# Staging of finished node blocks moved from the Vector queue to the Scalar queue in the main loop, with its own block counter and adjusted node-bound bookkeeping

A Trainium2 kernel in raw Bass, reviewed for correctness before it was run.

## The reference

~~~python
import numpy as np
import jax
import jax.numpy as jnp
def _softmax(x, axis=-1):
    return jax.nn.softmax(x, axis=axis)
def _gelu(x):
    return jax.nn.gelu(x, approximate=True)
def _silu(x):
    return jax.nn.silu(x)
def _sigmoid(x):
    return jax.nn.sigmoid(x)
def _layernorm(x, axis=-1, eps=1e-05):
    m = jnp.mean(x, axis=axis, keepdims=True)
    v = jnp.var(x, axis=axis, keepdims=True)
    return (x - m) / jnp.sqrt(v + eps)
def _scatter_add(tgt, idx, src, axis=0):
    return tgt.at[idx].add(src)
def _segment_sum(src, seg, n):
    return jax.ops.segment_sum(src, seg, n)
kernel_name = 'mk_gnn_resnorm_d1_gnn_r8_602edb'
def setup_inputs(seed: int=0):
    np.random.seed(seed)
    _w = jnp.asarray
    def _rec_inputs():
        import jax
        import jax.numpy as jnp
        _gk = jax.random.key(seed)
        x = -0.0003713 + 1 * jax.random.normal(jax.random.fold_in(_gk, 1), (6250, 128), jnp.float32)
        _s = jax.random.randint(jax.random.fold_in(_gk, 2), (50000,), 0, 6250, jnp.int32)
        _d = jax.random.randint(jax.random.fold_in(_gk, 3), (50000,), 0, 6250, jnp.int32)
        _loop = jnp.arange(6250, dtype=jnp.int32)
        src = jnp.concatenate([_s, _d, _loop])
        dst = jnp.concatenate([_d, _s, _loop])
        _o = jnp.argsort(dst, stable=True)
        src = src[_o]
        dst = dst[_o]
        edge_attr_64 = 0.000102155 + 1.00015 * jax.random.normal(jax.random.fold_in(_gk, 11), (106250, 64), jnp.float32)
        edge_weight = jax.random.uniform(jax.random.fold_in(_gk, 13), (106250,), jnp.float32, 0.0, 0.999999)
        return (x, src, dst, edge_attr_64, edge_weight)
    x, src, dst, edge_attr_64, edge_weight = _rec_inputs()
    def _L0_gnn_setup():
        import jax, jax.numpy as jnp
        import numpy as np
        N_NODES = 12500
        N_EDGES = 62500
        IN_CH = 128
        EDGE_CH = 64
        def _glorot(key, shape):
            fan_in, fan_out = (shape[0], shape[1])
            lim = (6.0 / (fan_in + fan_out)) ** 0.5
            return jax.random.uniform(key, shape, jnp.float32, -lim, lim)
        key = jax.random.key(seed)
        ks = jax.random.split(key, 14)
        x = jax.random.normal(ks[0], (N_NODES, IN_CH), jnp.float32)
        edge_index = jax.random.randint(ks[1], (2, N_EDGES), 0, N_NODES, jnp.int64)
        edge_attr = jax.random.normal(ks[2], (N_EDGES, EDGE_CH), jnp.float32)
        timestamps = jax.random.uniform(ks[3], (N_EDGES,), jnp.float32)
        We1 = _glorot(ks[4], (EDGE_CH, 2 * EDGE_CH))
        be1 = jnp.zeros((2 * EDGE_CH,), jnp.float32)
        We2 = _glorot(ks[5], (2 * EDGE_CH, IN_CH))
        be2 = jnp.zeros((IN_CH,), jnp.float32)
        Wt = _glorot(ks[6], (1, IN_CH))
        bt = jnp.zeros((IN_CH,), jnp.float32)
        Wn1 = _glorot(ks[7], (2 * IN_CH, IN_CH))
        bn1 = jnp.zeros((IN_CH,), jnp.float32)
        Wn2 = _glorot(ks[8], (IN_CH, IN_CH))
        bn2 = jnp.zeros((IN_CH,), jnp.float32)
        return {'x': x, 'edge_index': edge_index, 'edge_attr': edge_attr, 'timestamps': timestamps, 'We1': We1, 'be1': be1, 'We2': We2, 'be2': be2, 'Wt': Wt, 'bt': bt, 'Wn1': Wn1, 'bn1': bn1, 'Wn2': Wn2, 'bn2': bn2}
    _L0_gnn_all = _L0_gnn_setup()
    _L0_gnn_in = {k: v for k, v in _L0_gnn_all.items() if k in ('We1', 'be1', 'We2', 'be2', 'Wt', 'bt', 'Wn1', 'bn1', 'Wn2', 'bn2')}
    del _L0_gnn_all
    return {'x': x, 'src': src, 'dst': dst, 'edge_attr_64': edge_attr_64, 'edge_weight': edge_weight, 'L0_gnn_We1': _L0_gnn_in['We1'], 'L0_gnn_be1': _L0_gnn_in['be1'], 'L0_gnn_We2': _L0_gnn_in['We2'], 'L0_gnn_be2': _L0_gnn_in['be2'], 'L0_gnn_Wt': _L0_gnn_in['Wt'], 'L0_gnn_bt': _L0_gnn_in['bt'], 'L0_gnn_Wn1': _L0_gnn_in['Wn1'], 'L0_gnn_bn1': _L0_gnn_in['bn1'], 'L0_gnn_Wn2': _L0_gnn_in['Wn2'], 'L0_gnn_bn2': _L0_gnn_in['bn2']}
def reference(x, src, dst, edge_attr_64, edge_weight, L0_gnn_We1, L0_gnn_be1, L0_gnn_We2, L0_gnn_be2, L0_gnn_Wt, L0_gnn_bt, L0_gnn_Wn1, L0_gnn_bn1, L0_gnn_Wn2, L0_gnn_bn2):
    import jax
    import jax.numpy as jnp
    def _L0_gnn_ref(x, edge_index, edge_attr, timestamps, We1, be1, We2, be2, Wt, bt, Wn1, bn1, Wn2, bn2):
        import jax, jax.numpy as jnp
        import numpy as np
        N_NODES = 12500
        N_EDGES = 62500
        IN_CH = 128
        EDGE_CH = 64
        def _glorot(key, shape):
            fan_in, fan_out = (shape[0], shape[1])
            lim = (6.0 / (fan_in + fan_out)) ** 0.5
            return jax.random.uniform(key, shape, jnp.float32, -lim, lim)
        ts = timestamps[:, None]
        ef = jax.nn.relu(edge_attr @ We1 + be1) @ We2 + be2
        tw = jax.nn.sigmoid(ts @ Wt + bt)
        ef = ef * tw
        row, col = (edge_index[0], edge_index[1])
        combined = jnp.concatenate([x[row], ef], axis=1)
        msg = jax.nn.relu(combined @ Wn1 + bn1) @ Wn2 + bn2
        out = jax.ops.segment_sum(msg, col, num_segments=x.shape[0])
        return out + x
    edge_index = jnp.stack([src, dst])
    x = _layernorm(x + _L0_gnn_ref(x, edge_index, edge_attr_64, edge_weight, L0_gnn_We1, L0_gnn_be1, L0_gnn_We2, L0_gnn_be2, L0_gnn_Wt, L0_gnn_bt, L0_gnn_Wn1, L0_gnn_bn1, L0_gnn_Wn2, L0_gnn_bn2), axis=-1)
    return x
_drawn_inputs = setup_inputs
def setup_inputs(seed=0):
    import zlib
    import numpy as np
    out = dict(_drawn_inputs(seed))
    spreads = {'L0_gnn_be1': (0.0, 0.1),
     'L0_gnn_be2': (0.0, 0.1),
     'L0_gnn_bt': (0.0, 0.678),
     'L0_gnn_bn1': (0.0, 0.1),
     'L0_gnn_bn2': (0.0, 0.1)}
    factors = {'edge_weight': 8.0, 'L0_gnn_Wt': 7.903}
    for name, (base, spread) in spreads.items():
        noise = np.random.default_rng([zlib.crc32(name.encode()), seed]).standard_normal(out[name].shape)
        drawn = base * np.exp(spread * noise) if base else spread * noise
        out[name] = jnp.asarray(drawn.astype(out[name].dtype))
    for name, factor in factors.items():
        out[name] = (out[name] * factor).astype(out[name].dtype)
    return out
~~~

## The kernel before

This version passed the check below.

Parts that the change does not touch are left out, as marked.

~~~python
from contextlib import ExitStack
import concourse.bass as bass
from concourse import mybir
ALU = mybir.AluOpType
ACT = mybir.ActivationFunctionType
AX_X = mybir.AxisListType.X
F32 = mybir.dt.float32
BF16 = mybir.dt.bfloat16
I32 = mybir.dt.int32
DVE_ENGINE = mybir.EngineType.DVE
PE_ENGINE = mybir.EngineType.PE
ACT_ENGINE = mybir.EngineType.Activation
P = 128
TILES = 4
GE = TILES * P
SG = 4
SE = SG * GE
W = 64
EPS = 1e-5
NEWTON = 3
NEWTON_START = 0x5f375a86
RSTD_STEPS = 3 + 3 * NEWTON
BT = 4
XCH = 2
RING = 4
PAIR = 2
PE2 = PAIR * GE
EF_LAG, MSG_LAG, H_LAG, SUM_LAG, ADD_LAG, SUPER_LAG = 1, 2, 3, 3, 4, 6
RAW, RAW_BEFORE = 8, 4
ORDER = [0, 2, 1, 3]
SRC_AT = 7
PART = (6, PAIR * TILES - 6)
def gnn_kernel(nc, x, src, dst, edge_attr, edge_weight, We1, be1, We2, be2, Wt, bt, Wn1, bn1, Wn2, bn2, out):
    N, C = x.shape
    E, F = edge_attr.shape
    SUPERS = 1 + E // SE
    G = SUPERS * SG
    SHARED = SUPERS * SE - E
    PAIRS = G // PAIR
    BODY = 4
    SLOTS = PAIR * BODY
    TURNS = SUPERS // 2
    SPAN_TABLES = 4
    SUFFIX_STEPS = next(n for n in range(16) if 1 << n >= SUPERS)
    STEPS = PAIRS + SUPER_LAG - 1
    ROWS = [P, G - P]
    BN = BT * P
    FULL = N // BN
    LAST = N - FULL * BN
    BLOCKS = [(P, BT)] * FULL + [(LAST, 1)]
    CHUNKS = FULL // XCH
    JOBS = BLOCKS + [(P, BT)] * RAW_BEFORE
    ZERO = -(-(N + W) // len(BLOCKS))
# ... lines 54 to 56 left out
    table = nc.dram_tensor("node_table", (N, C), F32).ap()
    spans_dram = nc.dram_tensor("spans_dram", (G, 2), I32).ap()
    with ExitStack() as ctx:
        def sb(name, shape, dt=F32):
            return ctx.enter_context(nc.sbuf_tensor(name, shape, dt))
        def psum(name, shape):
            return ctx.enter_context(nc.psum_tensor(name, shape, F32))
        def sem(name):
            return ctx.enter_context(nc.semaphore(name))
# ... lines 66 to 168 left out
        class Room:
            def __init__(self, name, rows, n, at, free, bank, sums, counts, y, x_at):
                self.rows, self.bank, self.sums, self.counts, self.y, self.x_at = rows, bank, sums, counts, y, x_at
                self.at = at
# ... lines 173 to 190 left out
        table_blocks, table_last = by_block(table)
        def wait(eng, semaphore, value):
            if not (isinstance(value, int) and value <= 0):
                eng.wait_ge(semaphore, value)
# ... lines 195 to 215 left out
        def main_loop(eng, engine, step, finish, end, held):
# ... lines 217 to 229 left out
            with eng.Else():
                checked[engine] = True
                held.clear()
                held.update(before)
                for k in range(BODY):
                    step(1, k)
                    finish(1, k)
                held.clear()
                with eng.Fori(2, TURNS) as i:
                    for k in range(BODY):
                        step(i, k)
# ... lines 241 to 247 left out
        STAGE, TILE, Y, SCALE, ROWS_AT = 0, 1, 3, 0, 1
        def count_blocks(eng, name):
            blocks = eng.alloc_register(name)
            eng.reg_mov(blocks, 0)
            return blocks
        def lowest_of(engine, i):
            return nc.values_load(lowest[0:1, bass.ds(i * 2 - 2, 1)], engines=(engine,), min_val=0, max_val=N - 1)
        def finish_one(eng, blocks, low, work, last):
            b = eng.snap(blocks, min_val=0, max_val=FULL)
            with eng.If(low - b * BN >= BN):
                work(eng.snap(blocks, min_val=0, max_val=FULL - 1))
                if last:
                    eng.reg_add(blocks, blocks, 1)
        def widest_of(engine, m):
            return nc.values_load(widest[0:1, bass.ds(m, 1)], engines=(engine,), min_val=0, max_val=N - 1)
        def span_of(engine, g):
            return (nc.values_load(spans[0:1, bass.ds(g, 1), 0], engines=(engine,), min_val=0, max_val=N - 1),
                    nc.values_load(spans[0:1, bass.ds(g, 1), 1], engines=(engine,), min_val=0, max_val=N - 1))
        def least_of(engine, g):
            return nc.values_load_multi_w_load_instructions(
                spans[0:1, bass.ds(g, PAIR), 0], engines=(engine,), min_val=0, max_val=N - 1,
                skip_runtime_bounds_check_because="the least of the group's nodes, which the inputs bound")[1]
        def by_group(a):
            return [a[E - SE:E].rearrange("(g e) -> g e", e=GE),
# ... lines 272 to 281 left out
        N_WEIGHTS = len(loads_act) + len(loads_sp)
        @block.sync
        def _(sp):
# ... lines 285 to 287 left out
            def load_rows(tile, a, landed):
                last, first, second = by_group(a)
                for to, of in ((tile[0:SG, 0, :], last), (tile[SG:P, 0, :], first), (tile[0:ROWS[1], 1, :], second)):
                    sp.dma_start(to, of).then_inc(landed, 16)
            def load_edges(slot, start):
                sp.dma_start(ea[slot][:, :, :],
                             edge_attr[bass.ds(start, SE), :].rearrange("(g p j) f -> p g (j f)", p=P, j=TILES))\
                    .then_inc(ea_in[slot], 16)
            def load_weights_of(slot, start):
                sp.dma_start(ew[slot][:, :, :].rearrange("p g e -> p (g e)"),
                             edge_weight[bass.ds(start, SE)].rearrange("(a e) -> a e", a=1).to_broadcast([P, SE]))\
                    .then_inc(ew_in[slot], 16)
            def load_raw_e(n, a, b):
# ... lines 301 to 312 left out
            load_rows(dst_rows, dst, dst_in)
            for to, of in loads_sp:
                sp.dma_start(to, of).then_inc(weights_in, 16)
            for b, (rows, n) in enumerate(BLOCKS):
                sp.wait_ge(table_ready, b + 1)
# ... lines 318 to 327 left out
            sp.dma_start(spans[:, :, :], spans_dram.rearrange("(a g) k -> a g k", a=1)).then_inc(spans_in, 16)
            for to, of in loads_late:
                sp.dma_start(to, of).then_inc(late_in, 16)
            load_weights_of(1, 0)
            for m in range(2, SUPERS):
# ... lines 333 to 339 left out
        def _(pool):
# ... lines 341 to 347 left out
            def gather_rows(to, rows, index, landed):
                pool.indirect_dma_start(to, None, rows, bass.IndirectOffsetOnAxis(index, 0)).then_inc(landed, 16)
            for g in range(RAW):
                if g % 2 == 0 and g <= SG:
                    pool.wait_ge(raw_e_in[g // 2], 16)
                for t in range(TILES):
                    gather_rows(raw_rows[g][:, t * C:(t + 1) * C], x, raw_e[:, g, ORDER[t]:ORDER[t] + 1], raw_in[g])
            pool.wait_ge(src_e_ready, 2)
            wait_table(pool)
            for p in range(RAW // PAIR, PAIRS):
                if p >= RAW // PAIR + BODY:
                    pool.wait_ge(pre_ready, p - (BODY - 1))
                    pool.nop(nofuse=True)
                for q in range(PAIR):
                    for t in range(TILES):
                        if p < PAIRS - 1:
                            landed = gather_in[p % BODY][0 if q * TILES + t < PART[0] else 1]
                        else:
                            landed = last_gather_in[0 if q == 0 else 1 + t]
                        gather_rows(gathered[:, p % BODY * PAIR + q, t * C:(t + 1) * C], table,
                                    src_e[:, p * PAIR + q, t:t + 1], landed)
        @block.scalar
        def _(act):
            for to, of in loads_first:
                act.dma_start(to, of).then_inc(wn1_in, 16)
            for to, of in loads_act:
                act.dma_start(to, of).then_inc(weights_in, 16)
            act.wait_ge(zero_ready, 1)
            nc.scalar.activation(shift[:, 0:1], zero_c[:, :], ACT.Sigmoid).then_inc(full.y_done, 1)
            def zero_counts(b):
                at = slice(b * ZERO, min(N + W, (b + 1) * ZERO))
                nc.scalar.activation(counts[:, at], zero_c[:, :].to_broadcast([P, at.stop - at.start]), ACT.Copy)\
                    .then_inc(tables_zero, 1)
            for b, (rows, n) in enumerate(JOBS):
                act.wait_ge(xT_ps, b + 1)
                wait(act, table_ps, b - (RING - 1))
                nc.scalar.activation(xT[:, b % RING, 0:n, 0:rows],
                                     xT_banks[b % 2].rearrange("p (t n) -> p t n", t=BT)[:, 0:n, 0:rows],
                                     ACT.Copy).then_inc(xT_ready, 1)
                if b < len(BLOCKS):
                    zero_counts(b)
            act.wait_ge(weights_in, 16 * N_WEIGHTS)
            blocks = count_blocks(act, "act_blocks")
            def copy_sums(g, k):
                act.wait_ge(sum_ps, g + 1)
                nc.scalar.activation(found[:, k % BODY, :, 0, :], pair_sums, ACT.Copy).then_inc(sums_ready, 1)
            def copy_last_sums(q):
                act.wait_ge(sum_ps, PAIRS + q)
                nc.scalar.activation(found[:, (PAIRS - 1) % BODY, q, 0, :], last_sums[q], ACT.Copy)\
                    .then_inc(sums_ready, 1)
            def relu(at):
                return nc.scalar.activation(at, at, ACT.Relu)
            def last_step(at):
                act.wait_ge(last_pre, 1)
                relu(h[:, at, :]).then_inc(last_h, 1)
                copy_sums(PAIRS - 2, PAIRS - 2)
                for t in range(TILES):
                    act.wait_ge(last_pre, 2 + t)
                    relu(h[:, at + 1, t * C:(t + 1) * C]).then_inc(last_h, 1)
                    if t == TILES // 2 - 1:
                        copy_last_sums(0)
                copy_last_sums(1)
            def copy_raw(n):
                act.wait_ge(raw_xT_ps, n + 1)
                nc.scalar.activation(raw_xT, raw_bank, ACT.Copy).then_inc(raw_xT_ready, 1)
            def step(i, k):
                s = i * BODY + k
                if s >= PAIRS + 2:
                    if s == PAIRS + 2:
                        last_step((PAIRS - 1) % BODY * PAIR)
                    return
                if live(i, k, ADD_LAG):
                    copy_sums(s - ADD_LAG, k - ADD_LAG)
                if TILE < k <= TILE + BT // 2 and 1 <= i < TURNS:
                    if k == TILE + 1:
                        low["now"] = lowest_of(ACT_ENGINE, i)
                    finish_one(act, blocks, low["now"], lambda b: copy_tiles((k - TILE - 1) * 2), False)
                if live(i, k, H_LAG):
                    g = s - H_LAG
                    at = g % BODY * PAIR
                    act.wait_ge(pre_ready, g + 1)
                    relu(h[:, at:at + PAIR, :].rearrange("p q e -> p (q e)")).then_inc(h_ready, 1)
                if live(i, k, 0):
                    act.wait_ge(eaT_ps, s + 1)
                    nc.scalar.activation(eaT[:, k % 2, :], psT[:, :], ACT.Copy).then_inc(eaT_ready, 1)
                if s < RAW - RAW_BEFORE - 1:
                    copy_raw(s)
                if s == 0:
                    act.wait_ge(table_out[0], 16 * RING)
                    relu_h1(s)
                if s == 1:
                    act.wait_ge(table_out[1], 16 * RING)
                if live(i, k, 0):
                    if s < BODY:
                        for n in ([], [0], [1], [2, 3])[s]:
                            weigh(n)
                    else:
                        weigh(s)
                    if s:
                        relu_h1(s)
                if s == RAW - RAW_BEFORE - 2:
                    copy_raw(s + 1)
            def weigh(s):
                if s % 2 == 0:
                    act.wait_ge(ew_in[s // 2 % 2], s // BODY * 16 + 16)
                wait(act, efw_ready, s - 1)
                nc.scalar.activation(
                    tw[:, s % 2, :].rearrange("c (o i m) -> c o i m", o=2, i=2),
                    ew[s // 2 % 2][:, s % 2 * PAIR:(s % 2 + 1) * PAIR, :]
                    .rearrange("c q (p i o) -> c o i (q p)", i=2, o=2),
                    ACT.Sigmoid, bias=bt_c[:, :], scale=wt_c[:, :]).then_inc(tw_ready, 1)
            def relu_h1(s):
                act.wait_ge(h1_ps, s + 1)
                nc.scalar.activation(h1[:, s % 2, :], psH[:, :, :].rearrange("p r e -> p (r e)"), ACT.Relu,
                                     bias=be1_c[:, :]).then_inc(h1_ready, 1)
            def copy_tiles(t):
                nc.scalar.activation(y_rows[:, t:t + 2, :].rearrange("p t c -> p (t c)"), y_ps, ACT.Copy)\
                    .then_inc(y_copied, 1)
            def make_rows(room, b, tiles):
                act.wait_ge(room.shift_ready, b + 1)
                act.nop(nofuse=True)
                for t in tiles:
                    nc.scalar.activation(room.x_at(b, t, 1).rearrange("p a c -> p (a c)"), room.y[:, t, :],
                                         ACT.Identity, bias=shift[:, t:t + 1], scale=rstd[:, t:t + 1])\
                        .then_inc(room.y_done, 1)
            def make_block(b):
                make_rows(full, b, range(BT))
                store_block(b)
            def store_block(b):
                act.wait_ge(full.y_done, b * BT + (BT + full.free))
                act.dma_start(out_blocks[:, bass.ds(b, 1), :], x_sb[:, bass.ds(b, 1), :]).then_inc(y_out, 16)
            def finish(i, k):
                if k == ROWS_AT and 2 <= i <= TURNS:
                    finish_one(act, blocks, low["now"], make_block, True)
            low = {}
            straight_line(act, step, finish)
            b = act.snap(blocks, min_val=0, max_val=FULL)
            with act.If(b < FULL):
                b = act.snap(blocks, min_val=0, max_val=FULL - 1)
                make_rows(full, b, range(BT // 2))
                store_block(b)
                with act.If(b < FULL - 1):
                    with act.Fori(b + 1, FULL) as b:
                        make_block(b)
            act.wait_ge(y_out, 16 * (FULL + 1))
        @block.tensor
        def _(pe):
            def transpose_ids(a, b):
                rows = ids_f[0:ROWS[b], a, b, :].rearrange("g (p j) -> g j p", j=TILES)
                for q, j in enumerate(ORDER):
                    mm = nc.tensor.transpose(ids_banks[a][b][:, q * P:q * P + ROWS[b]], rows[:, j, :],
                                             ident[0:ROWS[b], 0:ROWS[b]])
                mm.then_inc((src_ps, dst_ps)[a], 1)
            def transpose_x(b):
                rows, n = JOBS[b]
                if b >= len(BLOCKS):
                    pe.wait_ge(raw_in[b - len(BLOCKS)], 16 * TILES)
                elif b % XCH == 0:
                    pe.wait_ge(x_in[b // XCH], 16)
                wait(pe, xT_ready, b - 1)
                of = x_sb[0:rows, b, :] if b < len(BLOCKS) else raw_rows[b - len(BLOCKS)]
                for q in range(n):
                    mm = nc.tensor.transpose(xT_banks[b % 2][:, q * P:q * P + rows],
                                             of[:, q * C:(q + 1) * C], ident[0:rows, 0:rows])
                mm.then_inc(xT_ps, 1)
            def multiply_x(b):
                rows, n = JOBS[b]
                pe.wait_ge(xT_ready, b + 1)
                wait(pe, table_ready, b - 3)
                for q in range(n):
                    mm = nc.tensor.matmul(table_banks[b % 4][0:rows, q * P:(q + 1) * P], xT[:, b % RING, q, 0:rows],
                                          wn1[:, 0, :], start=True, stop=True)
                mm.then_inc(table_ps, 1)
            pe.wait_ge(ident_ready, 2)
            for b in range(2):
                transpose_x(b)
# ... lines 524 to 536 left out
            pe.wait_ge(weights_in, 16 * N_WEIGHTS)
            blocks = count_blocks(pe, "pe_blocks")
            windows = pe.alloc_register("pe_windows")
            pe.reg_mov(windows, 0)
            def more_windows(m, s, k, wide):
                with pe.If(wide >= W):
                    wait(pe, efw_ready, upto(s - EF_LAG))
                    if isinstance(m, int) and m == SUPERS - 1:
                        pe.wait_ge(last_h, 1 + TILES)
# ... lines 546 to 560 left out
            def multiply_tile(rows, room, at, bank):
                nc.tensor.matmul(bank, room.sums[:, at], wn2[:, :], start=True, stop=False)
                return nc.tensor.matmul(bank, room.counts[:, at], bn2_all[:, :], start=False, stop=True)
            def node_tiles(b, t):
                if t == 0:
                    pe.wait_ge(staged, b * 2 + 2)
                    pe.nop(nofuse=True)
                for q in range(2):
# ... lines 569 to 579 left out
            def step(i, k):
# ... lines 581 to 583 left out
                raw = isinstance(i, int) and i == 0
                if k == TILE and not (isinstance(i, int) and not 1 <= i < TURNS):
                    low["now"] = lowest_of(PE_ENGINE, i)
                if raw and k == 3:
                    raw_product(3)
                    pe.wait_ge(late_in, 32)
                if live(i, k, 0):
                    wait(pe, eaT_ready, s)
                    if k % 2 == 0:
                        pe.wait_ge(ea_in[k // 2], i * 16 + 16)
# ... lines 594 to 608 left out
                if live(i, k, MSG_LAG):
# ... lines 610 to 615 left out
                    for q in range(PAIR):
                        for t in range(TILES):
                            of = slice((t * PAIR + q) * P, (t * PAIR + q + 1) * P)
                            mm = nc.tensor.matmul(psM[:, q, t * P:(t + 1) * P], efw[:, (k - MSG_LAG) % 2, of],
                                                  wn1[:, 1, :], start=True, stop=True)
                    mm.then_inc(msg_ps, 1)
# ... lines 622 to 673 left out
            def multiply_counts():
# ... lines 675 to 677 left out
                with pe.If(b < FULL):
                    b = pe.snap(blocks, min_val=0, max_val=FULL - 1)
                    pe.wait_ge(staged, b * 2 + 1)
                    pe.nop(nofuse=True)
                    for t in range(BT):
# ... lines 683 to 688 left out
            def raw_transposes(n):
                pe.wait_ge(raw_in[RAW_BEFORE + n], 16 * TILES)
                wait(pe, raw_ready, n)
                for q in range(TILES):
                    mm = nc.tensor.transpose(raw_bank[:, q * P:(q + 1) * P],
# ... lines 694 to 703 left out
            def finish_all(b):
                pe.wait_ge(staged, b * 2 + 2)
                pe.nop(nofuse=True)
                for q in range(BT):
# ... lines 708 to 710 left out
            def end():
                if checked[PE_ENGINE]:
                    multiply_counts()
                pe.wait_ge(last_pre, 1 + TILES)
                pe.wait_ge(acc_added, G)
                nc.tensor.matmul(last.bank[0:LAST, 0:C], sums[:, FULL * BN:N], wn2[:, :], start=False, stop=True)\
                    .then_inc(last.y_ps, 1)
                b = pe.snap(blocks, min_val=0, max_val=FULL)
                with pe.If(b < FULL):
                    b = pe.snap(blocks, min_val=0, max_val=FULL - 1)
                    pe.wait_ge(staged, b * 2 + 2)
                    pe.nop(nofuse=True)
                    for t in range(BT):
                        nc.tensor.matmul(end_banks[t], staged_sums[:, t * P:(t + 1) * P], wn2[:, :],
                                         start=False, stop=True).then_inc(end_ps if t < BT - 1 else full.y_ps, 1)
                    with pe.If(b < FULL - 1):
                        with pe.Fori(b + 1, FULL) as b:
# ... lines 728 to 731 left out
        def _(dve):
# ... lines 733 to 775 left out
            def ids_part(b):
# ... lines 777 to 790 left out
                if b == 14:
# ... lines 792 to 796 left out
                    nc.vector.memset(ids_f[0:1, 1, 0, 0:SHARED], -1.0).then_inc(dst_moved, 2)
            nc.vector.memset(sums[:, :], 0.0).then_inc(tables_zero, 1)
            nc.vector.memset(mean_var[:, :, :], 1.0).then_inc(mean_var_ready, 1)
            dve.wait_ge(wn1_in, 32)
# ... lines 801 to 825 left out
            def more_windows(m, s, wide):
                with dve.If(wide >= W):
                    dve.wait_ge(acc_added, upto(s - ADD_LAG) * PAIR)
                    if isinstance(s, int) and s > PAIRS + 1:
                        dve.wait_ge(last_counted, 2 * PAIR)
                    for q in range(SG):
                        lo, hi = span_of(DVE_ENGINE, m * SG + q)
                        with dve.If(hi - lo >= W):
# ... lines 834 to 838 left out
                            with dve.Fori(lo + W, hi + 1, W) as at:
# ... lines 840 to 846 left out
                                dve.wait_ge(more_hits, n)
                                add_at(counts, at, hits_more[:, :]).then_inc(more_counted, 1)
                                dve.wait_ge(more_sum, n)
                                add_at(sums, at, psE[:, 0, 0:W]).then_inc(more_added, 1)
                                dve.wait_ge(more_moved, n)
                                dve.wait_ge(more_counted, n)
                                dve.wait_ge(more_added, n)
            ahead = {}
            def make_pre(to, of, rows):
                return nc.vector.tensor_tensor(to, of, rows, ALU.add)
            def hot(g, k, q):
                find_hits(onehot[:, (k - MSG_LAG) % 2, q * TILES:(q + 1) * TILES, :],
                          dst_e[:, bass.ds(g * PAIR + q, 1), :].rearrange("p a t -> p (a t)")).then_inc(onehot_ready, 1)
            def hits(g, k):
                dve.wait_ge(onehot_ready, (g + 1) * PAIR)
# ... lines 862 to 886 left out
            def step(i, k):
# ... lines 888 to 897 left out
                if live(i, k, ADD_LAG):
                    g = s - ADD_LAG
                    lows = ahead.pop(k) if k in ahead else least_of(DVE_ENGINE, g * PAIR)
                    dve.wait_ge(sums_ready, g + 1)
                    wait(dve, acc_added, g * PAIR)
                    add_found(lows[0], (k - ADD_LAG) % BODY, 0).then_inc(acc_added, 1)
                if live(i, k, MSG_LAG):
                    g = s - MSG_LAG
                    if isinstance(g, int) and g == 0:
                        dve.wait_ge(dst_e_ready, 2)
                    hot(g, k, 0)
                if live(i, k, ADD_LAG):
                    g = s - ADD_LAG
                    dve.wait_ge(acc_added, g * PAIR + 1)
                    add_found(lows[1], (k - ADD_LAG) % BODY, 1).then_inc(acc_added, 1)
                if live(i, k, MSG_LAG):
                    hot(s - MSG_LAG, k, 1)
# ... lines 915 to 932 left out
                if live(i, k, EF_LAG):
                    if isinstance(i, int) and s < ADD_LAG:
                        dve.wait_ge(tw_ready, s - EF_LAG + 1)
                    second_layer(s - EF_LAG, k)
                if isinstance(i, int) and s == 1:
                    add_raw_bias(1)
                    find_lowest()
                if k < BODY - 1 and live(i, k + 1, ADD_LAG):
                    ahead[k + 1] = least_of(DVE_ENGINE, (s + 1 - ADD_LAG) * PAIR)
            last_lows = {}
            def last_step(s):
                at = (PAIRS - 1) % BODY * PAIR
                if s == PAIRS + 1:
                    g = s - ADD_LAG
                    lows = least_of(DVE_ENGINE, g * PAIR)
                    for n in (PAIRS - 2, PAIRS - 1):
                        last_lows[n] = least_of(DVE_ENGINE, n * PAIR)
                    dve.wait_ge(sums_ready, g + 1)
                    for q in range(PAIR):
                        dve.wait_ge(acc_added, g * PAIR + q)
                        add_found(lows[q], g % BODY, q).then_inc(acc_added, 1)
                    dve.wait_ge(hits_ready, PAIRS)
                    for n in range(2 * PAIR):
                        if n == 0:
                            dve.wait_ge(acc_added, (g + 1) * PAIR)
                        else:
                            dve.wait_ge(last_counted, n)
                        g, q = PAIRS - 2 + n // PAIR, n % PAIR
                        add_at(counts, last_lows[g][q], found[:, g % BODY, q, 1, :]).then_inc(last_counted, 1)
                    if not checked[DVE_ENGINE]:
                        stage_first_counts()
# ... lines 964 to 976 left out
            def add_sums(g, q):
                dve.wait_ge(sums_ready, g + 1 if g < PAIRS - 1 else g + 1 + q)
                dve.wait_ge(acc_added, g * PAIR + q)
                add_at(sums, last_lows[g][q], found[:, g % BODY, q, 0, :]).then_inc(acc_added, 1)
            def pre_tile(at, t):
                of = slice(t * C, (t + 1) * C)
                dve.wait_ge(last_gather_in[1 + t], 16)
                make_pre(h[:, at, of], psM[:, 1, of], gathered[:, at, of]).then_inc(last_pre, 1)
            def add_raw_bias(n):
                dve.wait_ge(raw_ps, n + 1)
                add_bias(raw_rows[RAW_BEFORE + n], raw_bank).then_inc(raw_ready, 1)
            blocks = count_blocks(dve, "dve_blocks")
            def stage_one(b, to, of):
                nc.vector.tensor_copy(to.rearrange("c (t p) -> c t p", t=BT),
                                      of[:, bass.ds(b * BN, BN)].rearrange("c (p t) -> c t p", t=BT))\
                    .then_inc(staged, 1)
            def stage(b):
                stage_one(b, staged_counts, counts)
                stage_one(b, staged_sums, sums)
            def stage_first_counts():
                b = dve.snap(blocks, min_val=0, max_val=FULL)
                with dve.If(b < FULL):
                    dve.wait_ge(last_counted, 2 * PAIR)
                    dve.nop(nofuse=True)
                    stage_one(dve.snap(blocks, min_val=0, max_val=FULL - 1), staged_counts, counts)
            def make_y(room, b, n, product):
                nc.vector.scalar_tensor_tensor(room.y, room.x_at(b, 0, n), 2.0, product,
# ... lines 1004 to 1016 left out
                nc.vector.tensor_scalar(var[0:room.rows, at], mean_var[0:room.rows, at, 1], EPS, None, ALU.add)\
                    .then_inc(room.rstd_step, 1)
                dve.wait_ge(room.rstd_step, b * RSTD_STEPS + 1)
                nc.vector.tensor_scalar(bits[0:room.rows, at], var[0:room.rows, at].bitcast(I32), 1, None,
                                        ALU.logical_shift_right).then_inc(room.rstd_step, 1)
                dve.wait_ge(room.rstd_step, b * RSTD_STEPS + 2)
                nc.vector.tensor_scalar(rstd[0:room.rows, at].bitcast(I32), bits[0:room.rows, at], -1.0,
                                        float(NEWTON_START), ALU.mult, ALU.add).then_inc(room.rstd_step, 1)
            def newton(room, b, at, n):
                before = b * RSTD_STEPS + (3 + 3 * n)
                to, own, x = half[0:room.rows, at], rstd[0:room.rows, at], var[0:room.rows, at]
                dve.wait_ge(room.rstd_step, before)
                nc.vector.tensor_tensor(to, own, x, ALU.mult).then_inc(room.rstd_step, 1)
                dve.wait_ge(room.rstd_step, before + 1)
                nc.vector.scalar_tensor_tensor(to, to, -0.5, own, ALU.mult, ALU.mult).then_inc(room.rstd_step, 1)
                dve.wait_ge(room.rstd_step, before + 2)
                nc.vector.scalar_tensor_tensor(own, to, 1.5, own, ALU.add, ALU.mult).then_inc(room.rstd_step, 1)
            def find_shift(room, b, at):
                dve.wait_ge(room.rstd_step, b * RSTD_STEPS + RSTD_STEPS)
                nc.vector.scalar_tensor_tensor(shift[0:room.rows, at], mean_var[0:room.rows, at, 0], -1.0,
                                               rstd[0:room.rows, at], ALU.mult, ALU.mult).then_inc(room.shift_ready, 1)
            def scale(room, b, at):
                start_scale(room, b, at)
                for m in range(NEWTON):
                    newton(room, b, at, m)
                find_shift(room, b, at)
            def make_row(room, b, t):
                nc.vector.tensor_scalar(room.x_at(b, t, 1), room.y[:, t:t + 1, :],
                                        rstd[0:room.rows, room.at][:, t:t + 1], shift[0:room.rows, room.at][:, t:t + 1],
                                        ALU.mult, ALU.add).then_inc(room.y_done, 1)
            def block_y(b):
                dve.wait_ge(y_copied, b * 2 + 2)
                dve.nop(nofuse=True)
                make_y(full, b, BT, y_rows)
            def block_scale(b):
                moments(full, b, BT)
                scale(full, b, full.at)
            low = {}
            def finish(i, k):
                if k == SCALE and not (isinstance(i, int) and not 2 <= i <= TURNS):
                    finish_one(dve, blocks, lowest_of(DVE_ENGINE, i - 1), block_scale, True)
                if k == STAGE and not (isinstance(i, int) and not 1 <= i < TURNS):
                    wait(dve, acc_added, i * SLOTS - SLOTS)
                    low["now"] = lowest_of(DVE_ENGINE, i)
                    finish_one(dve, blocks, low["now"], stage, False)
                if k == Y and not (isinstance(i, int) and not 1 <= i < TURNS):
                    finish_one(dve, blocks, low["now"], block_y, False)
            def y_of(b):
                dve.wait_ge(full.y_ps, b + 1)
                dve.nop(nofuse=True)
                make_y(full, b, BT, tiled(full.bank[:, :]))
            def end_tile(b, t):
                return nc.vector.scalar_tensor_tensor(full.y[:, t:t + 1, :], full.x_at(b, t, 1), 2.0,
                                                      tiled(end_banks[t]), ALU.mult, ALU.add)
            def last_y():
                dve.wait_ge(last.y_ps, 1)
                make_y(last, 0, 1, tiled(last.bank[0:LAST, 0:C]))
                moments(last, 0, 1)
            def finish_all(b):
                stage(b)
                y_of(b)
                moments(full, b, BT)
                scale(full, b, full.at)
            def end():
                dve.wait_ge(acc_added, G)
                b = dve.snap(blocks, min_val=0, max_val=FULL)
                with dve.If(b < FULL):
                    b = dve.snap(blocks, min_val=0, max_val=FULL - 1)
                    stage_one(b, staged_sums, sums)
                    last_y()
                    for t in range(BT + 1):
                        if t < BT - 1:
                            dve.wait_ge(end_ps, t + 1)
                            end_tile(b, t).then_inc(end_y, 1)
                        elif t == BT - 1:
                            dve.wait_ge(full.y_ps, b + 1)
                            dve.nop(nofuse=True)
                            end_tile(b, t).then_inc(full.y_ready, 1)
                        if t == BT:
                            dve.wait_ge(full.y_ready, b + 1)
                            dve.nop(nofuse=True)
                        elif t:
                            dve.wait_ge(end_y, t)
                        if t:
                            nc.vector.bn_stats(full.stats[:, t - 1, :], full.y[:, t - 1, :]).then_inc(full.stats_ready, 1)
                    moments(full, b, BT)
                    scale(full, b, slice(0, BT + 1))
# ... lines 1104 to 1119 left out
_INS = ['x', 'src', 'dst', 'edge_attr_64', 'edge_weight', 'L0_gnn_We1', 'L0_gnn_be1', 'L0_gnn_We2', 'L0_gnn_be2',
        'L0_gnn_Wt', 'L0_gnn_bt', 'L0_gnn_Wn1', 'L0_gnn_bn1', 'L0_gnn_Wn2', 'L0_gnn_bn2']
_OUT = ((6250, 128), 'float32')
def kernel(**inputs):
# ... lines 1124 to 1126 left out
    from concourse.bass_utils import run_bass_kernel_spmd as _run
    nc = _bacc.Bacc("TRN2", target_bir_lowering=False, num_devices=1)
    arrays, args = {}, []
    for name in _INS:
        a = _np.ascontiguousarray(inputs[name])
        arrays[f"in_{name}"] = a
        args.append(nc.dram_tensor(f"in_{name}", a.shape, _mybir.dt.from_np(a.dtype), kind="ExternalInput").ap())
    shape, dtype = _OUT
    args.append(nc.dram_tensor("out_y", shape, _mybir.dt.from_np(_np.dtype(dtype)), kind="ExternalOutput").ap())
# ... lines 1136 to 1139 left out
~~~

## The change

When no later edge group can touch a block of 512 nodes, its counts and sums are copied, transposed in the free dimension, into `staged_counts` and `staged_sums` for the node matmuls. The change takes those two copies off the Vector engine's main loop and gives them to the Scalar engine. Scalar waits for the adds of the turn's first step, loads the node bound there, and keeps a second counter, `act_staged`, because staging runs ahead of the row output that advances `act_blocks`. The previous turn's bound is kept as `low["before"]` for `make_block`.

~~~diff
--- before.py
+++ after.py
@@ -387,8 +387,9 @@
                 if b < len(BLOCKS):
                     zero_counts(b)
             act.wait_ge(weights_in, 16 * N_WEIGHTS)
             blocks = count_blocks(act, "act_blocks")
+            act_staged = count_blocks(act, "act_staged")
             def copy_sums(g, k):
                 act.wait_ge(sum_ps, g + 1)
                 nc.scalar.activation(found[:, k % BODY, :, 0, :], pair_sums, ACT.Copy).then_inc(sums_ready, 1)
             def copy_last_sums(q):
@@ -418,10 +419,8 @@
                     return
                 if live(i, k, ADD_LAG):
                     copy_sums(s - ADD_LAG, k - ADD_LAG)
                 if TILE < k <= TILE + BT // 2 and 1 <= i < TURNS:
-                    if k == TILE + 1:
-                        low["now"] = lowest_of(ACT_ENGINE, i)
                     finish_one(act, blocks, low["now"], lambda b: copy_tiles((k - TILE - 1) * 2), False)
                 if live(i, k, H_LAG):
                     g = s - H_LAG
                     at = g % BODY * PAIR
@@ -475,11 +474,22 @@
                 store_block(b)
             def store_block(b):
                 act.wait_ge(full.y_done, b * BT + (BT + full.free))
                 act.dma_start(out_blocks[:, bass.ds(b, 1), :], x_sb[:, bass.ds(b, 1), :]).then_inc(y_out, 16)
+            def stage(b):
+                for to, of in ((staged_counts, counts), (staged_sums, sums)):
+                    nc.scalar.activation(to.rearrange("c (t p) -> c t p", t=BT),
+                                         of[:, bass.ds(b * BN, BN)].rearrange("c (p t) -> c t p", t=BT), ACT.Copy)\
+                        .then_inc(staged, 1)
             def finish(i, k):
+                if k == STAGE and 1 <= i <= TURNS:
+                    low["before"] = low.get("now")
+                if k == STAGE and 1 <= i < TURNS:
+                    act.wait_ge(acc_added, (i * BODY - ADD_LAG + 1) * PAIR)
+                    low["now"] = lowest_of(ACT_ENGINE, i)
+                    finish_one(act, act_staged, low["now"], stage, True)
                 if k == ROWS_AT and 2 <= i <= TURNS:
-                    finish_one(act, blocks, low["now"], make_block, True)
+                    finish_one(act, blocks, low["before"], make_block, True)
             low = {}
             straight_line(act, step, finish)
             b = act.snap(blocks, min_val=0, max_val=FULL)
             with act.If(b < FULL):
@@ -1055,11 +1065,9 @@
             def finish(i, k):
                 if k == SCALE and not (isinstance(i, int) and not 2 <= i <= TURNS):
                     finish_one(dve, blocks, lowest_of(DVE_ENGINE, i - 1), block_scale, True)
                 if k == STAGE and not (isinstance(i, int) and not 1 <= i < TURNS):
-                    wait(dve, acc_added, i * SLOTS - SLOTS)
                     low["now"] = lowest_of(DVE_ENGINE, i)
-                    finish_one(dve, blocks, low["now"], stage, False)
                 if k == Y and not (isinstance(i, int) and not 1 <= i < TURNS):
                     finish_one(dve, blocks, low["now"], block_y, False)
             def y_of(b):
                 dve.wait_ge(full.y_ps, b + 1)
~~~

## The check

The check is the build for the chip, then a run in the instruction-level simulator with its race detector on. The run must end, and the outputs must be finite and agree with the reference within bounds. The ways it can end:

A. it passes
B. a data race: two accesses to the same memory (SBUF, PSUM or DRAM) that nothing orders, a PSUM bank conflict among them
C. a semaphore race: a wait that different increments can meet, or an increment or clear that is not ordered with a wait and can change what the wait sees
D. deadlock or hang: instructions wait on each other for ever, whether the build finds the cycle, the simulator stops, or the run times out
E. NaN or inf turns up in an output or on the way
F. wrong values: finite, but they differ from the reference by more than the check allows
G. a read of memory that was never written or still holds another tile's data, or an access out of bounds
H. the build refuses the kernel: no space, an operand or instruction that the hardware rules do not allow, or a check of the builder such as low-precision accumulation
I. the chip stops the program with an error

## The review, before the run

**Sizes.** E = 106250 gives SUPERS = 52, PAIRS = 104, TURNS = 26 and FULL = 12. STAGE = SCALE = 0, TILE = ROWS_AT = 1, Y = 3.

**`sums` and `counts`: Vector writes, Scalar now reads.**
- The read follows `act.wait_ge(acc_added, (i * BODY - ADD_LAG + 1) * PAIR)`, which is 8i-6. Vector's step (i,0) adds pair 4i-4 and leaves `acc_added` at exactly 8i-6.
- The old wait was 8i-8, so the new one covers every older super.
- It should also cover wide windows. `more_windows` waits for `upto(s - ADD_LAG) * PAIR`, so it appears to sit before the adds of its step. Its placement is in omitted lines.
- The next adds, in step (i,1), wait for `sums_ready` 4i-2. Scalar raises that in `copy_sums` at step (i,1), after the staging in its own program order.
- Later adds also start at `low` or above, and `low - b * BN >= BN` puts them past the block. Order and address both separate the accesses.

**`staged_counts` and `staged_sums`: overwritten while PE reads the previous block?**
- PE reads them in `node_tiles` before producing `y_ps`. Scalar reads that product in `copy_tiles` at k = 2 and 3 of the same turn, after `act.wait_ge(sum_ps, g + 1)`.
- The next staging is later on the same Scalar queue, so it follows PE's reads.
- PE's reuse of `y_ps` for the next block is still protected, since the Scalar copy out precedes the next `staged` increments.

**`staged`: two engines now increment it.**
- Scalar gives two per block in the loop. Vector gives the rest in `stage_first_counts`, `end` and `finish_all`.
- For every block Scalar stages, Vector waits in `block_y` for `y_copied` at b*2+2, which follows Scalar's staging and PE's wait. Vector's increments, and its writes to the staged buffers, therefore come after all of Scalar's.
- PE's waits 2b+1 and 2b+2 can be met only by the intended increments.

**Counters.**
- At turn i, `act_staged` holds the successes of turns below i.
- `make_block` at (i,1) uses `low["before"]`, the bound of turn i-1, and brings `act_blocks` to that same number before `copy_tiles` at (i,2).
- At i = TURNS, `low["before"]` is still set (`1 <= i <= TURNS`) and no new staging starts. The final tail sees the same count as before.
- Two loaded bounds are live together. `span_of` already keeps two loads live on one engine, so a load does not overwrite its predecessor.

**`lowest`.** Scalar now loads it at (1,0) instead of (1,2). `find_lowest` runs in Vector's step 1, and `acc_added` ≥ 2 comes only from Vector's step 4, so the value is written.

**The removed Vector wait.** Step (i,0) already waits `acc_added` at g*PAIR+1 = 8i-7, above the removed 8i-8. At i = 1 the removed wait was a no-op.

**Deadlock.**
- Scalar blocks in finish (i,0) after all its work of step (i,0). Vector's adds there need `sums_ready` 4i-3, raised at the head of Scalar's step (i,0). The sums come from PE step (i-1,3).
- PE waits for `staged` at (i,1), and none of the adds depends on that PE step. No cycle closes.

**Lost transitive order.** `staged` used to imply that Vector had finished all of step (i,0). It now implies only Vector's work through the adds. PE takes that wait only when a block finishes, so its handling of `psM`, `psE` and `onehot` cannot have relied on it.

**Operands and numerics.** The copy is [128, 4, 128] with two free dimensions, from a register offset bounded by FULL-1. Scalar reads SBUF and writes SBUF. `ACT.Copy` is already used here, and the Trainium skill's "ScalarE: Activation LUTs" lists copy among the functions present in every table set. Values are only moved.

**Least trusted place.** The `acc_added` wait on Scalar, together with the omitted position of `more_windows` and the omitted body of `straight_line`. About 17 edges per node make a 512-edge group span about 30 nodes, well under W = 64, so the wide path should not run.

A 88%, B 4%, C 2%, D 2%, E 0.5%, F 1.5%, G 0.5%, H 1%, I 0.5%

Forecast: A

## The result

The version passed the check. It also gave the right result on a Trainium2 chip.

## An earlier try

An earlier version of this change failed with a data race:

~~~text
RaceCondition: Single-core race (core 0)
READ(staged_own) without proper synchronization with prior op WRITE(staged_own) which is DVE instruction #1032, but this READ is only synchronized with DVE instructions through #1031.
Prior Instruction I-19987 : DVE TensorCopy out=[dt.float32@staged_own_set:[[1536, 128], [1, 512]]] in=[dt.float32@acc_set:R[DVE_tmp_19992][[12628, 128], [1, 4], [4, 128]]]  update:S[staged]++1
Current Instruction I-11845 :  PE Matmult out=[dt.float32@psM_set:[[1024, 128], [1, 128]]] in=[dt.float32@wn2_set:[[128, 128], [1, 128]], dt.float32@staged_own_set:[[1536, 128], [1, 128]]] start_tensor_calc=False stop_tensor_calc=True tile_size=(128, 128) tile_position=(0, 0)  update:S[end_ps]++1
~~~

From that version to this one:

~~~diff
--- before.py
+++ after.py
@@ -382,18 +382,19 @@
                 act.wait_ge(xT_ps, b + 1)
                 wait(act, table_ps, b - (RING - 1))
                 nc.scalar.activation(xT[:, b % RING, 0:n, 0:rows],
                                      xT_banks[b % 2].rearrange("p (t n) -> p t n", t=BT)[:, 0:n, 0:rows],
                                      ACT.Copy).then_inc(xT_ready, 1)
                 if b < len(BLOCKS):
                     zero_counts(b)
             act.wait_ge(weights_in, 16 * N_WEIGHTS)
             blocks = count_blocks(act, "act_blocks")
+            act_staged = count_blocks(act, "act_staged")
             def copy_sums(g, k):
                 act.wait_ge(sum_ps, g + 1)
                 nc.scalar.activation(found[:, k % BODY, :, 0, :], pair_sums, ACT.Copy).then_inc(sums_ready, 1)
             def copy_last_sums(q):
                 act.wait_ge(sum_ps, PAIRS + q)
                 nc.scalar.activation(found[:, (PAIRS - 1) % BODY, q, 0, :], last_sums[q], ACT.Copy)\
                     .then_inc(sums_ready, 1)
             def relu(at):
                 return nc.scalar.activation(at, at, ACT.Relu)
@@ -479,19 +480,19 @@
                     nc.scalar.activation(to.rearrange("c (t p) -> c t p", t=BT),
                                          of[:, bass.ds(b * BN, BN)].rearrange("c (p t) -> c t p", t=BT), ACT.Copy)\
                         .then_inc(staged, 1)
             def finish(i, k):
                 if k == STAGE and 1 <= i <= TURNS:
                     low["before"] = low.get("now")
                 if k == STAGE and 1 <= i < TURNS:
                     act.wait_ge(acc_added, (i * BODY - ADD_LAG + 1) * PAIR)
                     low["now"] = lowest_of(ACT_ENGINE, i)
-                    finish_one(act, blocks, low["now"], stage, False)
+                    finish_one(act, act_staged, low["now"], stage, True)
                 if k == ROWS_AT and 2 <= i <= TURNS:
                     finish_one(act, blocks, low["before"], make_block, True)
             low = {}
             straight_line(act, step, finish)
             b = act.snap(blocks, min_val=0, max_val=FULL)
             with act.If(b < FULL):
                 b = act.snap(blocks, min_val=0, max_val=FULL - 1)
                 make_rows(full, b, range(BT // 2))
                 store_block(b)
~~~

## Which parts matter

Each of these was run through the same check:

- the change without its part at lines 1059 to 1061 (from `wait(dve, acc_added, i * SLOTS - SLOTS)`) of the kernel before: failed with a data race ("RaceCondition: Single-core race (core 0) / WRITE(staged_own) without proper synchronization with prior op READ(staged_own) which is PE instruction #550, but this WRITE is only synchronized with PE instructions through #544. / Prior Instruction I-8167 :  PE Matmult out=[dt.float32@psS_set+128:[[512, 128], [1, 128]]] in=[dt.float32@bn2_all_set:[[128, 128], [1, 128]], dt.float32@staged_own_set+512:[[1536, 128], [1, 128]]] start_tensor_calc=False stop_tensor_calc=True tile_size=(128, 128) tile_position=(0, 0) ")

## Why

**The staged buffers now have one main-loop writer.** `PE` takes its operands after waits such as `pe.wait_ge(staged, b * 2 + 2)`. That wait counts on each earlier block having added exactly two to `staged`. Scalar's `stage` adds two per block, and Vector's loop call `finish_one(dve, blocks, low["now"], stage, False)` is gone.

The run that kept lines 1059 to 1061 decides this point. Both engines then staged each block, four increments instead of two. `PE` could pass its wait on one engine's increments while the other engine still had its copy to write. The detector reported a `WRITE(staged_own)` unordered with a `PE` read in a `bn2_all_set` matmul. The text does not name the writing engine.

**The counter decides how often a block is staged.** `finish_one` reads its register, tests `low - b * BN >= BN`, and advances only when `last` is true. Scalar's `blocks` is advanced by the `finish_one` call that runs `make_block`, at k = `ROWS_AT` = 1, one turn after staging. Staging runs at k = `STAGE` = 0.

In the earlier try, staging used `blocks` with `False`. Suppose block b is first staged in turn i-1, and the bound of turn i-2 did not yet clear it. At (i, 0) the register still holds b, and the bound has not fallen if, as the name `SUFFIX_STEPS` suggests, it is a suffix minimum. The test succeeds again and b is staged twice, with two surplus increments.

The error fits this. Vector's tail writes the sums with an update of `staged`, and a `PE` matmul that updates `end_ps` reads them. `PE` was ordered only through the preceding Vector instruction. That agrees with `pe.wait_ge(acc_added, G)` doing real work while the `staged` wait was met by surplus. With `act_staged` and `True`, the register advances at staging time and each block is staged once.

**Two bounds keep the lagging work in step.** `low["before"]` gives `make_block` at (i, 1) the bound of turn i-1. That brings `blocks` level with what was staged before turn i, so `copy_tiles` at k = 2 and 3 picks the block staged in turn i.

Passing `low["now"]` there could choose the block just staged. In code order, Scalar would stop in `make_rows` on `room.shift_ready`. Vector raises that in `block_scale`, after `block_y`, which waits for `y_copied`. Scalar raises `y_copied` only in the later `copy_tiles`. Scalar and Vector would wait on each other (not run).

**Reads of `sums` and `counts`.** Scalar waits for 8i-6, which Vector reaches after both adds of pair 4i-4. All pairs of older supers are below that value. Vector's next ordinary add needs `sums_ready` 4i-2, which Scalar raises after staging in its own queue.

**Reuse of the staged buffers.** Scalar copies the block's product out in `copy_tiles` before it next stages in the loop. In the tail, Vector writes them only after `block_y` has seen `y_copied`, which follows Scalar's staging.

**Not settled.** No run isolates the value 8i-6 or `low["before"]`. Why the earlier race was reported in the tail and not in the loop is not shown, since parts of `PE`'s step are left out. The placement of `more_windows` and the body of `straight_line` are also left out.

## On a chip

The simulator pass left open whether the semaphore order holds under real timing; the version then gave the right result on a Trainium2 chip, as the result states. One right result cannot exclude a rare interleaving, and the Trainium skill's "Trainium Architecture — The Big Picture" says the engines run independently and that unsynchronised access to the same memory is a real hazard. Nothing shown says whether the change made the kernel faster.

## The review in hindsight

The forecast was right. The deciding step was the counter check: "At turn i, `act_staged` holds the successes of turns below i", together with `make_block` bringing `act_blocks` to that same number before `copy_tiles`. That is exactly where the earlier try differed. The claim that "PE's waits 2b+1 and 2b+2 can be met only by the intended increments" is the other half, and both failing runs break it by adding surplus to `staged`.

One possible weakness is the ranking. The review named the `acc_added` wait, together with the omitted position of `more_windows` and body of `straight_line`, as the place deserving least trust. By its own sums, that wait is already two above the 8i-8 that covers the ordinary adds of every older super. The runs point instead to the number of stagings per block. The review worked out what `act_staged` holds but did not work out what the shared register would have done: a second staging of the same block at the next (i, 0).

## What to carry to other kernels

When work moves to another engine that already has a progress counter, check at which step that counter advances. If the moved work runs ahead of the advance, it can repeat an item, and the surplus increments can let a later wait pass too soon. Count increments per item against the waits, and confirm that the old producer is removed: here both a repeated staging and a second stager showed up as data races on the staged buffer. Follow any bound or flag shared between early and late stages, so that each stage uses the value of the turn whose work it continues, which for a lagging stage is an earlier turn's value, as `low["before"]` is here.
